# A change to a kernel

A Trainium2 kernel in Tile for eight cores. Each change is traced through the code before it is run; then its result is given, and at the end why.

## The inputs

From the reference program:

~~~python
kernel_name = 'mk_flamingo_gated_d2_seqx_r4_65e72b'
~~~

The reference program's inputs, by name, type and shape, before any split over the cores:

~~~text
x: bfloat16 [16, 256, 256]
ctx_1024: bfloat16 [16, 256, 256]
g_xattn: bfloat16 [2]
g_ffn: bfloat16 [2]
L0_ffn_w_gate: bfloat16 [704, 256]
L0_ffn_w_up: bfloat16 [704, 256]
L0_ffn_w_down: bfloat16 [256, 704]
L1_ffn_w_fc: bfloat16 [1024, 256]
L1_ffn_b_fc: bfloat16 [1024]
L1_ffn_w_proj: bfloat16 [256, 1024]
L1_ffn_b_proj: bfloat16 [256]
~~~

## The kernel

This version passes the check below. Parts that the changes do not touch are left out, as marked.

~~~python
import numpy as np
import ml_dtypes
from concourse import mybir
A = mybir.AluOpType
F = mybir.ActivationFunctionType
AX = mybir.AxisListType
dt = mybir.dt
f32, bf, f16, u16, u32, i32 = dt.float32, dt.bfloat16, dt.float16, dt.uint16, dt.uint32, dt.int32
RANKS = ("core_a", "core_b", "hbm")
WS = 64.0
HS = 1.0 / 16
KMAX = 361.0
def input_shard_spec():
    return {
        "x": (RANKS, None, None),
        "ctx_1024": (RANKS, None, None),
        "L0_ffn_w_gate": (RANKS, None),
        "L0_ffn_w_up": (RANKS, None),
        "L0_ffn_w_down": (RANKS, None),
        "L1_ffn_w_fc": (RANKS, None),
        "L1_ffn_w_proj": (RANKS, None),
    }
def constants():
# ... lines 24 to 33 left out
    sin = np.concatenate([-np.sin(fr), np.sin(fr)], 1)
    cs = np.stack([cos, sin], 1).reshape(2, 128, 2, 16).transpose(1, 0, 2, 3)
    cs = np.concatenate([cs.reshape(128, 64), 16.0 * cs.reshape(128, 64)], 1).astype(np.float16)
    slope = 4.0 * 2.0 ** (-8.0 * np.arange(1, 17) / 16.0)
    s1 = slope.astype(bfn)
    s2 = (slope - s1.astype(np.float64)).astype(bfn)
    s3 = (slope - s1.astype(np.float64) - s2.astype(np.float64)).astype(bfn)
    qa = np.zeros((128, 16, 32), bfn)
    qa[:, :, 16], qa[:, :, 17], qa[:, :, 18] = s1, s2, s3
    ka = np.zeros((128, 2, 16, 32), bfn)
    kp = (tok - 255.0).reshape(2, 128).T[:, :, None, None]
    ka[:, :, :, 16:19] = kp.astype(bfn)
    ka[:, :, :, 19] = 1.0
    eye = np.eye(128)
    idf = eye.astype(np.float16)
    idb = np.concatenate([eye, -eye], 1).astype(bfn)
    one = np.ones((128, 128), bfn)
    one[0] = 1.0 / 16
    w = lambda v: np.ascontiguousarray(v).view(np.uint16).reshape(128, -1)
    c0 = np.concatenate([w(lt), w(idf)], 1)
    c1 = np.concatenate([w(cs), w(idb), w(one)], 1)
    return np.ascontiguousarray(c0), np.ascontiguousarray(c1), np.concatenate([w(qa), w(qa), w(ka)], 1)
TP = ((2.0, 2.7, 5.8, 2.0, 0.7, 0.7, 6.3, 2.1, 2.1, 6.6, 9.5, 8.5), (6.4, 0.5, 8.4, 6.8, 9.3, 2.9, 5.8, 5.8, 5.8, 5.8, 5.3, 0.1), (2.9, 6.1, 6.1, 3.5, 5.1, 5.3, 8.3, 5.3, 4.1, 6.5, 3.8, -0.8), (8.4, 1.3, 2.6, 4.3, 9.0, 6.1, 6.2, 5.0, 6.1, 7.1, 6.3, 8.9))
GM = 0.3
OP = {'w0': 1.0, 'g': 9.0, 'g0': 3.7, 'a0': 9.6, 'a1': 1.5, 'wd': 2.2, 'wl': 3.6, 'kv0': 6.8, 'kv1': 9.2}
class Op:
    def __init__(self, choices, after=None, tag=None, aset=None):
        self.choices, self.after, self.tag, self.aset = choices, after, tag, aset
def interleave(chains, engines, slots, events, filler=None):
    free = {e: 0.0 for e in engines}
    aset = [None]
    slots = {k: [0.0] * n for k, n in slots.items()}
    class C:
        pass
    live = []
    for pri, g in chains:
        c = C()
        c.g, c.pri, c.t, c.eng, c.lab = g, pri, 0.0, None, {}
        c.req = next(g)
        live.append(c)
    def advance(c, val=None):
        try:
            c.req = c.g.send(val)
        except StopIteration:
            live.remove(c)
    end = 0.0
    while live:
        best = []
        moved = False
        for c in list(live):
            r = c.req
# ... lines 85 to 117 left out
            elif r[0] == "set":
                events[r[1]] = c.t + r[2]
                advance(c)
                moved = True
            elif r[0] == "wait":
                if r[1] in events:
                    if events[r[1]] > c.t:
# ... lines 125 to 150 left out
    return max([end] + list(events.values()))
def v1(n):
    return ("V", 0.06 + n * 0.00104)
def v2(n):
    return ("V", 0.06 + n * 0.00052)
def v4(n):
    return ("V", 0.06 + n * 0.00026)
def g1(n):
    return ("G", 0.1 + n * 0.0022)
def sa(n):
    return ("S", 0.05 + n * 0.00084)
def pe(n, k=1):
    return ("T", 0.015 * k + n * 0.00047)
def kernel(tc, ins, outs):
    nc = tc.nc
    out = outs[0]
    V, S, G, T = nc.vector, nc.scalar, nc.gpsimd, nc.tensor
# ... lines 168 to 171 left out
    with tc.sbuf_pool(name="per", bufs=1) as P, tc.sbuf_pool(name="wk", bufs=2) as W, tc.sbuf_pool(name="ch", bufs=4) as CH, tc.sbuf_pool(name="wq", bufs=1) as W1, \
            tc.psum_pool(name="banks", bufs=7) as QS, tc.psum_pool(name="warm", bufs=1) as QW:
        xb = [P.tile([128, 2, 256], bf, name=f"xb{b}") for b in range(2)]
        cb = [P.tile([128, 2, 256], bf, name=f"cb{b}") for b in range(2)]
        gu = P.tile([88, 2, 256], bf, name="gu")
        dn = P.tile([64, 352], bf, name="dn")
        fp = P.tile([128, 2, 256], bf, name="fp")
        k0 = P.tile([128, 640], u16, name="k0")
        k1 = P.tile([128, 128 + 384], u16, name="k1")
        qk = [P.tile([128, 2048], u16, name=f"qk{b}") for b in range(2)]
        va = [P.tile([128, 2, 16, 17], bf, name=f"va{b}") for b in range(2)]
        gt = P.tile([128, 4], bf, name="gt")
        tg = P.tile([128, 4], f32, name="tg")
        bias = P.tile([1, 1024], bf, name="bias")
        bias1 = P.tile([33, 256], bf, name="bias1")
        wall0 = P.tile([128, 8, 352], f16, name="wall0")
        walld = P.tile([128, 8, 192], f16, name="walld")
        wall1 = P.tile([128, 8, 512], bf, name="wall1")
        ev = [P.tile([128, 8, 256 + (c == 0)], bf, name=f"ev{c}") for c in range(4)]
        nc.sync.dma_start(out=gu[:, 0, :], in_=ins["L0_ffn_w_gate"][:, :])
        nc.scalar.dma_start(out=gu[:, 1, :], in_=ins["L0_ffn_w_up"][:, :])
        nc.sync.dma_start(out=cb[0][:], in_=ins["ctx_1024"][0].rearrange("(t p) d -> p t d", p=128))
        nc.scalar.dma_start(out=xb[0][:], in_=ins["x"][0].rearrange("(t p) d -> p t d", p=128))
        nc.sync.dma_start(out=k0[:], in_=d_c0[:, :])
        nc.scalar.dma_start(out=gt[:, 0:2], in_=ins["g_xattn"][None, :].broadcast_to([128, 2]))
        nc.scalar.dma_start(out=gt[:, 2:4], in_=ins["g_ffn"][None, :].broadcast_to([128, 2]))
        for f in range(2):
            nc.sync.dma_start(out=dn[32 * f:32 * f + 32, :], in_=ins["L0_ffn_w_down"][:, 352 * f:352 * f + 352])
        nc.sync.dma_start(out=cb[1][:], in_=ins["ctx_1024"][1].rearrange("(t p) d -> p t d", p=128))
        nc.sync.dma_start(out=xb[1][:], in_=ins["x"][1].rearrange("(t p) d -> p t d", p=128))
        nc.sync.dma_start(out=k1[:], in_=d_c1[:, :])
        nc.sync.dma_start(out=qk[0][:], in_=d_c2[:, :])
# ... lines 204 to 210 left out
        idf = k0[:, 512:640].bitcast(f16)
        cs = k1[:, 0:64].bitcast(f16).rearrange("p (t a e) -> p t a e", t=2, a=2)
        cq = k1[:, 64:128].bitcast(f16).rearrange("p (t a e) -> p t a e", t=2, a=2)
        qa = [qk[c // 2][:, 512 * (c % 2):512 * (c % 2) + 512].bitcast(bf).rearrange("p (h e) -> p h e", h=16) for c in range(4)]
        ka = [qk[b][:, 1024:2048].bitcast(bf).rearrange("p (t h e) -> p t h e", t=2, h=16) for b in range(2)]
        idb = k1[:, 128:256].bitcast(bf)
        nid = k1[:, 256:384].bitcast(bf)
        one = k1[:, 384:512].bitcast(bf)
        mh = P.tile([128, 1], f32, name="mh")
        V.memset(mh[:], -0.5)
        events = {"gu": 2.5, "c0": 3.2, "x0": 3.6, "k0": 4.2, "g": 5.0, "dn": 5.5, "c1": 6.0, "x1": 6.5, "k1": 7.0, "fp": 8.5, "qk0": 8.5, "qk1": 11.0}
        tags = {"u": 3, "d": 3, "M_x": 4, "q_x": 5, "qq": 1, "xq": 6, "sq": 2, "sg": 1, "up": 3, "h": 2, "a_h": 3, "M_h": 4, "hq": 5, "hT": 6, "qn": 3, "qm1": 4, "qm2": 5,
                "qT": 6, "PT0": 1, "PT1": 2, "o": 3, "d3": 3, "y3": 5, "xT3": 6, "M3": 4, "g": 1, "y1": 2, "M1": 4, "hT1": 6}
        def tl(shape, dtp, name):
            if name in tags:
                return CH.tile(shape, dtp, name=name, tag=f"ch{tags[name]}")
            return (W if name in ("c2", "km1", "km2", "ka") else CH).tile(shape, dtp, name=name)
        def cp(e, o, i):
            if e is S:
                S.activation(o, i, F.Copy)
            else:
                e.tensor_copy(o, i)
        tgd = P.tile([128, 1], f32, name="tgd")
        xs = P.tile([128, 12, 257], f32, name="xs")
        G.memset(xs[:, :, 256], (256 * 1e-5) ** 0.5)
        x1 = [xs[:, c, 0:256] for c in range(4)]
        x2 = [xs[:, 4 + c, 0:256] for c in range(4)]
        x3 = [xs[:, 8 + c, 0:256] for c in range(4)]
        kT = [P.tile([128, 4, 256], bf, name=f"kT{b}") for b in range(2)]
        fin = [P.tile([128, 256 + (c == 0)], bf, name=f"fin{c}") for c in range(4)]
        km = P.tile([128, 2], f32, name="km")
        sums = [P.tile([128, 4], f32, name=f"sums{c}") for c in range(4)]
        w0 = P.tile([128, 352], f16, name="w0")
        wd0 = P.tile([128, 192], f16, name="wd0")
        w1 = P.tile([128, 512], bf, name="w1")
        wg = wall0[:].rearrange("p r (m c n) -> p r m c n", m=2, c=2)
        wd = walld[:].rearrange("p r (c f n) -> p r c f n", c=3, f=2)
        wf = wall1[:, :, 0:256].rearrange("p r (c n) -> p r c n", c=2)
        wp = wall1[:, :, 256:512].rearrange("p r (c q n) -> p r c q n", c=2, q=4)
        shared = [wall0[:], walld[:], wall1[:]] + [e[:] for e in ev]
        groups = [list(range(8))]
        def store(c):
            b, t = divmod(c, 2)
            ov = out.rearrange("(r b) s d -> b s r d", b=2)[b, 128 * t:128 * t + 128]
            nc.sync.dma_start(out=ov, in_=ev[c][:, :, 0:256])
        def chains(cc):
            def gather(i, dst, src):
                cc.remote_dma_broadcast_einops(dst[:], src[:], remote_sem=cc.sems[i], repeat="R p f -> S p R f")
                cc.wait_inc(cc.sems[i], 16, acquire=[dst[:]])
            def fp4w(src, dst, p, m, nb, key):
                n = m * 16 * nb
                am = W1.tile([128, m, nb], f32, name=f"am_{key}")
                yield Op([v1(n)])
                V.tensor_reduce(out=am[0:p], in_=src.rearrange("p m j b -> p m b j"), axis=AX.X, op=A.max, apply_absolute_value=True)
                yield Op([v1(m * nb)], tag="am")
                V.tensor_scalar(out=am[0:p], in0=am[0:p], scalar1=1.0 / 6.0, scalar2=1e-12, op0=A.mult, op1=A.max)
                iv = W1.tile([128, m, nb], f32, name=f"iv_{key}")
                yield Op([("V", m * nb * .0083)])
# ... lines 269 to 271 left out
                a = W1.tile([128, m, 16, nb], f32, name=f"a_{key}")
                M = W1.tile([128, m, 16, nb], f32, name=f"M_{key}")
                q = W1.tile([128, m, 16, nb], f16, name=f"q_{key}")
                s16 = W1.tile([128, m, nb], f16, name=f"s16_{key}")
# ... lines 276 to 278 left out
                def both(i, f, after):
                    for h in range(m):
                        e = yield Op([v1(k), g1(k)], after=[f"{after}{h}" if i != "a" else "iv0"], tag=f"{i}{h}")
                        f(e, h)
# ... lines 283 to 293 left out
            def ch_w0():
                yield ("wait", "gu")
                guq = P.tile([88, 2, 256], f16, name="guq")
                yield from fp4w(gu[:].rearrange("p m (b j) -> p m j b", j=16), guq[:].rearrange("p m (j b) -> p m j b", j=16), 88, 2, 16, "gu")
                yield ("wait", "k0")
                yield ("+", "QS", 1)
                yield Op([pe(352, 4)])
                pt = QS.tile([128, 4, 256], f16, name="sm")
                for m in range(2):
                    for c in range(2):
                        T.transpose(pt[:, 2 * m + c, 0:88], guq[:, m, 128 * c:128 * c + 128], idf[0:88, 0:88])
                yield Op([sa(352)])
                S.activation(w0[:].rearrange("p (m n) -> p m n", m=4), pt[:, :, 0:88], F.Copy)
                yield ("-", "QS", 1)
                yield Op([("G", 1.0)])
                gather(0, wall0, w0)
                yield ("set", "w0", 4.0)
            def ch_wd():
                yield Op([("G", .1)])
                G.memset(wd0[96:128, 128:192], 0.0)
                yield ("wait", "dn")
                dnq = P.tile([64, 352], f16, name="dnq")
                yield from fp4w(dn[:, None, :].rearrange("p m (b j) -> p m j b", j=16), dnq[:, None, :].rearrange("p m (j b) -> p m j b", j=16), 64, 1, 22, "dn")
                yield ("+", "QS", 1)
                yield Op([pe(192, 3)])
                pt = QS.tile([128, 3, 64], f16, name="sm")
                for c in range(3):
                    n = min(128, 352 - 128 * c)
                    T.transpose(pt[0:n, c, :], dnq[:, 128 * c:128 * c + n], idf[0:64, 0:64])
                v = wd0[:].rearrange("p (c n) -> p c n", c=3)
                yield Op([sa(256)])
                S.activation(v[:, 0:2], pt[:, 0:2], F.Copy)
                S.activation(v[0:96, 2], pt[0:96, 2], F.Copy)
                yield ("-", "QS", 1)
                yield ("set", "wd0", 0.0)
            def ch_wl():
                yield ("wait", "fp")
                ab = W1.tile([128, 2, 8], bf, name="ab_w")
                yield Op([v1(512)])
                V.tensor_reduce(out=ab[:], in_=fp[:].rearrange("p m (b j) -> p m b j", j=32), axis=AX.X, op=A.max, apply_absolute_value=True)
                yield Op([v1(16)])
                V.tensor_scalar(out=ab[:].bitcast(u16), in0=ab[:].bitcast(u16), scalar1=0x7F80, scalar2=None, op0=A.bitwise_and)
                M = W1.tile([128, 2, 16, 8], bf, name="M_w")
                yield Op([v4(256)])
                V.tensor_scalar(out=M[:], in0=ab[:, :, None, :].broadcast_to([128, 2, 16, 8]), scalar1=2.0 ** -126, scalar2=24.0, op0=A.max, op1=A.mult)
                y = W1.tile([128, 2, 32, 8], bf, name="y_w")
                yield Op([v1(512)])
                V.tensor_tensor(out=y[:], in0=fp[:].rearrange("p m (b j) -> p m j b", j=32), in1=M[:, :, 0:1, :].broadcast_to([128, 2, 32, 8]), op=A.add)
                yield ("+", "QS", 1)
                yield Op([pe(1024, 6)])
                pt = QS.tile([128, 2, 2, 128], f32, name="sm")
                for m in range(2):
                    T.matmul(pt[:, m], lhsT=M[:, m], rhs=nid[:, None, :].broadcast_to([128, 2, 128]), start=True, stop=False)
                    for c in range(2):
                        T.matmul(pt[:, m, c], lhsT=y[:, m, 16 * c:16 * c + 16, :], rhs=idb, start=False, stop=c == 1)
                yield Op([sa(512)])
                S.activation(w1[:, 0:512], pt[:].rearrange("p m c n -> p (m c n)"), F.Copy)
                yield ("-", "QS", 1)
                yield ("set", "w1p", 0.0)
            def ch_g():
                yield ("wait", "wd0")
                yield Op([("G", 1.0)])
                gather(1, walld, wd0)
                yield ("set", "wd", 3.5)
                yield ("wait", "w1p")
                yield Op([("G", 1.0)])
                gather(2, wall1, w1)
                yield ("set", "w1", 5.0)
            def ch_g0():
                yield ("wait", "g")
                yield Op([sa(4)], aset="e")
                S.activation(tg[:], gt[:], F.Tanh)
                yield Op([("G", 0.2)])
                G.tensor_scalar(out=tgd[:], in0=tg[:, 2:3], scalar1=1.0 / (WS * HS), scalar2=None, op0=A.mult)
                yield ("set", "tg", 0.0)
            def ch_a(b):
                yield ("wait", f"c{b}")
                c2 = tl([128, 2, 256], f32, "c2")
                yield Op([sa(512)])
                S.activation(c2[:], cb[b][:], F.Square)
                yield ("wait", "k0")
                yield ("+", "QS", 1)
                yield Op([pe(768 * 4, 3)])
                r = QS.tile([128, 2, 256], f32, name="sm")
                rr[b] = r
                T.matmul(r[:, 0], lhsT=lt[:, 0], rhs=c2[:, 0], start=True, stop=True)
                T.matmul(r[:, 1], lhsT=lt[:, 1], rhs=c2[:, 0], start=True, stop=False)
                T.matmul(r[:, 1], lhsT=lt[:, 0], rhs=c2[:, 1], start=False, stop=True)
                yield ("set", f"r{b}", 0.0)
                yield ("wait", f"u{2 * b}")
                yield ("wait", f"u{2 * b + 1}")
                yield ("-", "QS", 1)
                cv = c2[:].rearrange("p t (h e) -> p (t h) e", e=16)
                yield ("wait", "w1")
                for k in (8, 4, 2, 1):
                    yield Op([g1(32 * k)])
                    G.tensor_tensor(out=cv[:, :, 0:k], in0=cv[:, :, 0:k], in1=cv[:, :, k:2 * k], op=A.add)
                yield Op([v1(32)])
                V.tensor_reduce(out=km[:, b:b + 1], in_=cv[:, :, 0], axis=AX.X, op=A.max)
                yield ("set", f"ks{b}", 0.0)
            rr = [None, None]
            def ch_kv(b):
                yield ("wait", f"c{b}")
                yield ("wait", f"qk{b}")
                ch = cb[b][:].rearrange("p t (h e) -> p t h e", h=16)
                m1 = tl([128, 2, 16, 16], bf, "km1")
                m2 = tl([128, 2, 16, 16], bf, "km2")
                for t in range(2):
                    e = yield Op([("G", .63), ("V", .2)])
                    e.tensor_tensor(out=m1[:, t], in0=ch[:, t], in1=cs[:, t, 0, None, :].broadcast_to([128, 16, 16]), op=A.mult)
                    e = yield Op([("G", .39), ("V", .14)])
                    e.tensor_tensor(out=m2[:, t, :, 0:8], in0=ch[:, t, :, 8:16], in1=cs[:, t, 1, None, 0:8].broadcast_to([128, 16, 8]), op=A.mult)
                    e = yield Op([("G", .39), ("V", .14)])
                    e.tensor_tensor(out=m2[:, t, :, 8:16], in0=ch[:, t, :, 0:8], in1=cs[:, t, 1, None, 8:16].broadcast_to([128, 16, 8]), op=A.mult)
                    e = yield Op([("G", .6), ("V", .2)])
                    e.tensor_tensor(out=ka[b][:, t, :, 0:16], in0=m1[:, t], in1=m2[:, t], op=A.add)
                yield Op([("G", .14)])
                G.memset(va[b][:, :, :, 16], 1.0)
                e = yield Op([("G", .55), ("S", .55)])
                cp(e, va[b][:, :, :, 0:16], ch)
                yield ("+", "QS", 1)
                yield Op([pe(1024, 8)])
                pt = QS.tile([128, 4, 256], bf, name="sm")
                for t in range(2):
                    sv = ka[b][:, t].rearrange("p h e -> p (h e)")
                    for c in range(4):
                        T.transpose(pt[:, c, 128 * t:128 * t + 128], sv[:, 128 * c:128 * c + 128], idb)
                yield Op([sa(1024)])
                S.activation(kT[b][:], pt[:], F.Copy)
                yield ("-", "QS", 1)
                yield ("set", f"kv{b}", 0.0)
            def ch_tile(c):
                b, t = divmod(c, 2)
                xv = xb[b][:, t]
                yield ("wait", f"x{b}")
                sm0 = tl([128, 1], f32, "sm0")
                xs = tl([128, 256], bf, "sq")
                yield Op([("S", .41)], tag="sum")
                S.activation(xs[:], xv, F.Identity, accum_out=sm0[:])
                nm, rs = yield from stats(xv, sm0[:], "a")
                rg = tl([128, 1], f32, "rg")
                yield ("wait", "tg")
                yield Op([("G", .26)])
                G.tensor_scalar(out=rg[:], in0=rs, scalar1=tg[:, 0:1], scalar2=16.0, op0=A.mult, op1=A.mult)
                yield ("wait", f"r{b}")
                u = tl([128, 256], f32, "u")
                yield Op([("V", .4)])
                V.scalar_tensor_tensor(out=u[:], in0=xv, scalar=nm, in1=rr[b][:, t], op0=A.add, op1=A.mult)
                yield ("set", f"u{c}", 0.0)
                yield Op([("V", .4)], tag="sum")
                V.scalar_tensor_tensor(out=x1[c].rearrange("p (j b) -> p b j", j=16), in0=u[:].rearrange("p (b j) -> p b j", j=16), scalar=rg[:],
                                       in1=xv.rearrange("p (b j) -> p b j", j=16), op0=A.mult, op1=A.add, accum_out=sums[c][:, 0:1])
                yield ("set", f"x1_{c}", 0.0)
                yield ("pri", TP[c][1])
                yield from stage_bx(c)
                yield ("wait", "w0")
                yield ("pri", TP[c][3])
                yield from stage_bf(c)
                yield ("wait", f"kv{b}")
                yield ("pri", TP[c][6])
                yield from stage_c(c)
                yield ("wait", "w1")
                yield ("pri", TP[c][9])
                yield from stage_d(c)
                if c == 0:
                    yield ("wait", "ks0")
                    yield ("wait", "ks1")
                    yield Op([("G", .2)])
                    G.tensor_tensor(out=fin[0][:, 256:257], in0=km[:, 0:1], in1=km[:, 1:2], op=A.add)
                yield Op([("G", 1.0)])
                gather(3 + c, ev[c], fin[c])
                yield ("set", f"s{c}", 0.3)
                yield ("wait", f"s{c}")
                yield Op([("D", 1.5)])
                yield ("set", f"e{c}", 1.2)
                yield ("wait", f"e{c}")
                store(c)
                yield Op([("D", 1.6)])
                yield ("set", f"out{c}", 1.4)
            others = {"w0": ch_w0(), "g": ch_g(), "g0": ch_g0(), "a0": ch_a(0), "a1": ch_a(1), "wd": ch_wd(), "wl": ch_wl(), "kv0": ch_kv(0), "kv1": ch_kv(1)}
            return [(OP[k], v) for k, v in others.items()] + [(TP[c][0], ch_tile(c)) for c in range(4)]
        def stats(xv, sm, key):
            n = 256 if key == "a" else 257
            sq = tl([128, 257], bf, "sq")
            ss = tl([128, 1], f32, f"ss_{key}")[:]
            yield Op([("S", .41)], tag="ss")
            S.activation(sq[:, 0:n], xv, F.Square, accum_out=ss)
            nm = tl([128, 1], f32, f"nm_{key}")
            yield Op([("G", .17)], tag="nm", after=["sum"])
            G.tensor_scalar(out=nm[:], in0=sm, scalar1=-1.0 / 256, scalar2=None, op0=A.mult)
            ve = tl([128, 1], f32, f"ve_{key}")
            yield Op([("G", .34)], after=["ss", "nm"])
            G.tensor_scalar(out=ve[:], in0=sm, scalar1=nm[:], scalar2=ss, op0=A.mult, op1=A.add)
            if n == 256:
                yield Op([("G", .17)])
                G.tensor_scalar(out=ve[:], in0=ve[:], scalar1=256 * 1e-5, scalar2=None, op0=A.add)
            rs = tl([128, 1], f32, f"rs_{key}")
            yield Op([("G", .52)], tag="rs")
            G.tensor_tensor(out=rs[:], in0=ve[:], in1=mh[:], op=A.pow)
            return nm[:], rs[:]
        xT0 = [None] * 4
        def stage_bx(c):
            x = x1[c]
            nm, rs = yield from stats(xs[:, c], sums[c][:, 0:1], "b")
            d = tl([128, 16, 16], f32, "d")
            e = yield Op([("V", .26), ("S", .4)], after=["nm"])
            if e is S:
                S.activation(d[:].rearrange("p j b -> p (j b)"), x, F.Identity, bias=nm)
            else:
                V.tensor_scalar(out=d[:].rearrange("p j b -> p (j b)"), in0=x, scalar1=nm, scalar2=None, op0=A.add)
            am = tl([128, 16], f32, "am_x")
            yield Op([v1(256)], tag="amx")
            V.tensor_reduce(out=am[:], in_=d[:].rearrange("p j b -> p b j"), axis=AX.X, op=A.max, apply_absolute_value=True)
            yield Op([v1(70)], after=["amx", "rs"])
            V.tensor_scalar(out=am[:], in0=am[:], scalar1=rs, scalar2=6e-12 / 16, op0=A.mult, op1=A.max)
            yield ("pri", TP[c][2])
            iv = tl([128, 16], f32, "iv_x")
            yield Op([v1(100)])
            V.reciprocal(iv[:], am[:])
            yield Op([v1(70)])
            V.tensor_scalar(out=iv[:], in0=iv[:], scalar1=rs, scalar2=6.0, op0=A.mult, op1=A.mult)
            e = yield Op([v1(256), g1(256)])
            e.tensor_tensor(out=d[:], in0=d[:], in1=iv[:, None, :].broadcast_to([128, 16, 16]), op=A.mult)
            E = tl([128, 16, 16], f32, "M_x")
            yield Op([v2(256)])
            V.tensor_scalar(out=E[:].bitcast(u32), in0=d[:].bitcast(u32), scalar1=0x7F800000, scalar2=None, op0=A.bitwise_and)
            M = tl([128, 16, 16], f16, "q_x")
            yield Op([v2(256)])
            V.tensor_scalar(out=M[:], in0=E[:], scalar1=1.0, scalar2=768.0, op0=A.max, op1=A.mult)
            s16 = tl([128, 16], f16, "s16_x")
            q = tl([128, 16, 16], f16, "qq")
            e = yield Op([v1(256), g1(256)], tag="qa")
            e.tensor_tensor(out=q[:], in0=d[:], in1=M[:], op=A.add)
            yield Op([("G", 0.21)], after=["amx"], tag="s16")
            G.tensor_scalar(out=s16[:], in0=am[:], scalar1=16.0 / 6.0, scalar2=None, op0=A.mult)
            yield Op([v2(256)], after=["qa"])
            V.tensor_tensor(out=q[:], in0=q[:], in1=M[:], op=A.subtract)
            xq = tl([128, 256], f16, "xq")
            yield Op([v2(256)])
            V.tensor_tensor(out=xq[:].rearrange("p (j b) -> p j b", j=16), in0=q[:], in1=s16[:, None, :].broadcast_to([128, 16, 16]), op=A.mult)
            yield ("+", "QS", 1)
            yield Op([pe(256, 2)])
            pt = QS.tile([128, 2, 128], f16, name="sm")
            for k in range(2):
                T.transpose(pt[:, k], xq[:, 128 * k:128 * k + 128], idf)
            xT0[c] = P.tile([128, 2, 128], f16, name=f"xT0_{c}")
            e = yield Op([v2(256), sa(256)])
            cp(e, xT0[c][:], pt[:])
            yield ("-", "QS", 1)
        def stage_bf(c):
# ... lines 544 to 546 left out
            def gate_up(hf):
                ps[hf] = [QS.tile([128, 512], f32, name="sm") for _ in range(2)]
                for m in range(2):
                    yield Op([pe(704, 2)], tag=f"p{hf}{m}", after=[])
                    for k in range(2):
                        T.matmul(ps[hf][m][:, 0:352], lhsT=xT0[c][:, k], rhs=wg[:, 4 * hf:4 * hf + 4, m, k, :], start=k == 0, stop=k == 1)
# ... lines 553 to 596 left out
            M = tl([128, 2, 16, 22], f16, "M_h")
# ... lines 598 to 608 left out
            yield ("pri", TP[c][5])
            yield ("wait", "wd")
            yield ("+", "QS", 1)
            yield Op([pe(768, 6)], tag="hTp")
            pt = QS.tile([128, 2, 3, 128], f16, name="sm")
# ... lines 614 to 625 left out
            pd = QS.tile([128, 256], f32, name="sm")
# ... lines 627 to 634 left out
        def transp_q(c):
            pt = QS.tile([128, 4, 128], bf, name="sm")
            sv = qa[c].rearrange("p h e -> p (h e)")
            for k in range(4):
                T.transpose(pt[:, k], sv[:, 128 * k:128 * k + 128], idb)
            return pt
        def stage_c(c, exact=False):
# ... lines 642 to 656 left out
            if exact:
                qT = tl([128, 4, 128], bf, "qT")
                V.tensor_copy(qT[:], transp_q(c)[:])
                for kk in range(2):
                    for pr in range(2):
                        for hh in range(2):
                            ps = QS.tile([128, 2, 256], f32, name="sm")
# ... lines 664 to 676 left out
            po = QS.tile([128, 16, 17], f32, name="sm")
            pss = [None] * 8
            def scores(i):
                kk, r = i // 4, 32 * (i % 4)
                yield Op([pe(600, 8)], after=["qT"], tag=f"s{i // 2}")
                for u in range(2):
                    pss[i + u] = QS.tile([128, 2, 2, 128], f32, name="sm")
                for ki in range(2):
                    for kt in range(2):
                        for u in range(2):
                            T.matmul(pss[i + u][:, ki, kt], lhsT=kT[b][r + 32 * u:r + 32 * u + 32, 2 * kk + ki, 128 * kt:128 * kt + 128], rhs=qT[r + 32 * u:r + 32 * u + 32, 2 * kk + ki, :], start=True, stop=True)
# ... lines 688 to 690 left out
            for i in range(8):
                kk, r = i // 4, 32 * (i % 4)
                PT = tl([128, 2, 2, 128], bf, f"PT{i % 2}")
# ... lines 694 to 721 left out
        def stage_d(c):
# ... lines 723 to 728 left out
            V.tensor_reduce(out=ex[:], in_=d[:].rearrange("p j b -> p b j"), axis=AX.X, op=A.max, apply_absolute_value=True)
            yield Op([v1(8)])
            V.tensor_scalar(out=ex[:].bitcast(u32), in0=ex[:].bitcast(u32), scalar1=0x7F800000, scalar2=None, op0=A.bitwise_and)
            M = tl([128, 16, 8], bf, "M3")
            yield Op([v2(128)])
            V.tensor_scalar(out=M[:], in0=ex[:, None, :].broadcast_to([128, 16, 8]), scalar1=2.0 ** -126, scalar2=24.0, op0=A.max, op1=A.mult)
            y = tl([128, 32, 8], bf, "y3")
            e = yield Op([v1(256), g1(256)])
            e.tensor_tensor(out=y[:], in0=d[:], in1=M[:, 0:1, :].broadcast_to([128, 32, 8]), op=A.add)
            yield ("+", "QS", 1)
            yield Op([pe(512, 3)])
            pt = QS.tile([128, 2, 128], f32, name="sm")
            T.matmul(pt[:], lhsT=M[:], rhs=nid[:, None, :].broadcast_to([128, 2, 128]), start=True, stop=False)
            for k in range(2):
                T.matmul(pt[:, k], lhsT=y[:, 16 * k:16 * k + 16, :], rhs=idb, start=False, stop=k == 1)
            xT = tl([128, 2, 128], bf, "xT3")
            e = yield Op([v1(256), sa(256)], tag="xT")
            cp(e, xT[:], pt[:])
            yield ("-", "QS", 1)
            g = tl([128, 4, 32, 8], bf, "g")
            yield ("+", "QS", 2)
            ph = [QS.tile([128, 512], f32, name="sm") for _ in range(2)]
            yield Op([pe(1024, 2)], after=[])
            for hf in range(2):
                T.matmul(ph[hf][:], lhsT=one[0:1], rhs=bias[0:1, 512 * hf:512 * hf + 512], start=True, stop=False)
            for hf in range(2):
                yield Op([pe(1024, 2)], tag=f"ph{hf}", after=["xT"] if hf == 0 else ["ph0"])
                for k in range(2):
                    T.matmul(ph[hf][:], lhsT=xT[:, k], rhs=wf[:, 4 * hf:4 * hf + 4, k, 0:128], start=False, stop=k == 1)
            for hf in range(2):
                yield Op([sa(512)], after=[f"ph{hf}"], aset="g")
                S.activation(g[:, 2 * hf:2 * hf + 2].rearrange("p q j b -> p q b j"), ph[hf][:].rearrange("p (q b j) -> p q b j", q=2, j=32), F.Gelu, scale=16.0)
                yield ("-", "QS", 1)
            yield ("pri", TP[c][10])
            e1 = tl([128, 4, 8], bf, "e1")
            yield Op([v1(1024)])
            V.tensor_reduce(out=e1[:], in_=g[:].rearrange("p q j b -> p q b j"), axis=AX.X, op=A.max, apply_absolute_value=True)
            yield Op([v1(32)])
            V.tensor_scalar(out=e1[:].bitcast(u16), in0=e1[:].bitcast(u16), scalar1=0x7F80, scalar2=None, op0=A.bitwise_and)
            M1 = tl([128, 4, 16, 8], bf, "M1")
            yield Op([v4(512)], tag="M1")
            V.tensor_scalar(out=M1[:], in0=e1[:, :, None, :].broadcast_to([128, 4, 16, 8]), scalar1=2.0 ** -126, scalar2=24.0, op0=A.max, op1=A.mult)
            y1 = tl([128, 4, 32, 8], bf, "y1")
            yield Op([v2(1024)], tag="y1")
            V.tensor_tensor(out=y1[:], in0=g[:], in1=M1[:, :, 0:1, :].broadcast_to([128, 4, 32, 8]), op=A.add)
            yield ("+", "QS", 2)
            pq = [QS.tile([128, 2, 2, 128], f32, name="sm") for _ in range(2)]
            yield Op([pe(1024, 4)], after=["M1"])
            for q in range(4):
                T.matmul(pq[q // 2][:, q % 2], lhsT=M1[:, q], rhs=nid[:, None, :].broadcast_to([128, 2, 128]), start=q % 2 == 0, stop=False)
            yield ("pri", TP[c][11])
            hT = tl([128, 4, 2, 128], bf, "hT1")
            for u in range(2):
                yield Op([pe(512, 4)], after=["y1"], tag=f"pq{u}")
                for q in (2 * u, 2 * u + 1):
                    for k in range(2):
                        T.matmul(pq[u][:, q % 2, k], lhsT=y1[:, q, 16 * k:16 * k + 16, :], rhs=idb, start=False, stop=q % 2 + k == 2)
            for u in range(2):
                e = yield Op([sa(512), v1(512)], after=[f"pq{u}"], tag=f"hT{u}")
                cp(e, hT[:, 2 * u:2 * u + 2], pq[u][:])
                yield ("-", "QS", 1)
            yield ("+", "QS", 1)
            pd = QS.tile([128, 256], f32, name="sm")
            yield Op([pe(256, 1)], after=[])
            T.matmul(pd[:], lhsT=one[32:33], rhs=bias1[32:33, :], start=True, stop=False)
            for u in range(2):
                yield Op([pe(1024, 4)], after=[f"hT{u}"])
                for q in (2 * u, 2 * u + 1):
                    for k in range(2):
                        T.matmul(pd[:], lhsT=hT[:, q, k], rhs=wp[:, :, k, q, :], start=False, stop=q + k == 4)
            yield Op([("V", .4)])
            V.scalar_tensor_tensor(out=fin[c][:, 0:256].rearrange("p (b j) -> p b j", j=32), in0=pd[:].rearrange("p (b j) -> p b j", j=32), scalar=tg[:, 3:4],
                                   in1=x3[c].rearrange("p (j b) -> p b j", j=32), op0=A.mult, op1=A.add)
            yield ("-", "QS", 1)
        engines = {"V": V, "S": S, "G": G, "T": T, "D": None}
        slots = {"QS": 7}
        ET = mybir.EngineType
        with tc.collective(replica_groups=groups, shared_outs=shared, sems=7) as cc:
            zero = P.tile([128, 512], bf, name="zero")
            V.memset(zero[:], 0.0)
            wps = QW.tile([128, 512], f32, name="wps")
            def filler():
                T.matmul(wps[:], lhsT=zero[:, 0:128], rhs=zero[:], start=True, stop=True)
            with tc.manual_schedule(engines={ET.DVE, ET.Activation, ET.Pool, ET.PE}):
                interleave(chains(cc), engines, slots, events, filler)
        kf = P.tile([128, 1], bf, name="kf")
        V.tensor_reduce(out=kf[:], in_=ev[0][:, :, 256], axis=AX.X, op=A.max)
        pt = QS.tile([128, 128], f32, name="sm")
        T.matmul(pt[0:1, :], lhsT=kf[:], rhs=idb, start=True, stop=True)
        kx = P.tile([1, 1], f32, name="kx")
        V.tensor_reduce(out=kx[:], in_=pt[0:1, :], axis=AX.X, op=A.max)
        ki = P.tile([1, 1], i32, name="ki")
        V.tensor_scalar(out=ki[:], in0=kx[:], scalar1=KMAX, scalar2=None, op0=A.is_gt)
# ... lines 822 to 824 left out
                def redo():
                    yield from stage_c(c, True)
                    yield from stage_d(c)
# ... lines 828 to 833 left out
~~~

## The check

Each version is built for the chip and then run in the instruction-level simulator with its race detector on. The run must end, and the outputs must be finite and agree with the reference within bounds. A version can fail by a data race, a semaphore race, a deadlock, NaN or inf, wrong values, a read of memory that it has not written, or a refusal by the build. The simulator fills memory that was never written with NaN and refuses most reads of bytes that still belong to an earlier tile. Tile gives a tile its slot at its first write; tiles of one tag take their slots in the order in which the code first writes them, while other ready work may be reordered; a deadlock over slots is found when the kernel is built. The race detector takes semaphore waits and drains, with what follows from them, as order. Queue order serves between TensorE's matmuls and transposes, except in the row-tile case below; on another engine it does not order a compute instruction's write after an earlier compute instruction's read, whatever the distance. It also counts as data races, when nothing orders them, two engines on one PSUM bank and 32-partition quadrant, reads included; two matmuls from different row tiles of one tiling mode into one bank and quadrant; and two Pool instructions in which different Q7 cores both read or both write the same 16 partitions, the cores being counted from each operand's start partition. A wait on an engine's compute instruction covers its earlier compute instructions. Most reads of SBUF or PSUM bytes last written under another tensor's name are refused, padding included.

## Change 1, to the kernel above

~~~diff
--- before.py
+++ after.py
@@ -53,9 +53,9 @@
     c0 = np.concatenate([w(lt), w(idf)], 1)
     c1 = np.concatenate([w(cs), w(idb), w(one)], 1)
     return np.ascontiguousarray(c0), np.ascontiguousarray(c1), np.concatenate([w(qa), w(qa), w(ka)], 1)
-TP = ((2.0, 2.7, 5.8, 2.0, 0.7, 0.7, 6.3, 2.1, 2.1, 6.6, 9.5, 8.5), (6.4, 0.5, 8.4, 6.8, 9.3, 2.9, 5.8, 5.8, 5.8, 5.8, 5.3, 0.1), (2.9, 6.1, 6.1, 3.5, 5.1, 5.3, 8.3, 5.3, 4.1, 6.5, 3.8, -0.8), (8.4, 1.3, 2.6, 4.3, 9.0, 6.1, 6.2, 5.0, 6.1, 7.1, 6.3, 8.9))
+TP = ((1, 1, 1, 1, 1, 1, 1, 1, 1, 1, 1, 1), (1.1, 1.1, 1.1, 1.1, 1.1, 1.1, 1.1, 1.1, 1.1, 1.1, 1.1, 1.1), (3, 3, 3, 3, 3, 3, 3, 3, 3, 3, 3, 3), (3.1, 3.1, 3.1, 3.1, 3.1, 3.1, 3.1, 3.1, 3.1, 3.1, 3.1, 3.1))
 GM = 0.3
-OP = {'w0': 1.0, 'g': 9.0, 'g0': 3.7, 'a0': 9.6, 'a1': 1.5, 'wd': 2.2, 'wl': 3.6, 'kv0': 6.8, 'kv1': 9.2}
+OP = {"w0": 0, "g": 0.1, "g0": 0.2, "a0": 0.3, "a1": 2.5, "wd": 1.05, "wl": 2.2, "kv0": 2, "kv1": 2.3, "s0": 1, "s1": 1.5}
 class Op:
     def __init__(self, choices, after=None, tag=None, aset=None):
         self.choices, self.after, self.tag, self.aset = choices, after, tag, aset
@@ -216,15 +216,15 @@
         idb = k1[:, 128:256].bitcast(bf)
         nid = k1[:, 256:384].bitcast(bf)
         one = k1[:, 384:512].bitcast(bf)
-        mh = P.tile([128, 1], f32, name="mh")
+        mh = P.tile([128, 2], f32, name="mh")
         V.memset(mh[:], -0.5)
         events = {"gu": 2.5, "c0": 3.2, "x0": 3.6, "k0": 4.2, "g": 5.0, "dn": 5.5, "c1": 6.0, "x1": 6.5, "k1": 7.0, "fp": 8.5, "qk0": 8.5, "qk1": 11.0}
         tags = {"u": 3, "d": 3, "M_x": 4, "q_x": 5, "qq": 1, "xq": 6, "sq": 2, "sg": 1, "up": 3, "h": 2, "a_h": 3, "M_h": 4, "hq": 5, "hT": 6, "qn": 3, "qm1": 4, "qm2": 5,
-                "qT": 6, "PT0": 1, "PT1": 2, "o": 3, "d3": 3, "y3": 5, "xT3": 6, "M3": 4, "g": 1, "y1": 2, "M1": 4, "hT1": 6}
+                "qT": 6, "PT0": 1, "PT1": 2, "o": 3, "d3": 3, "gm": 3, "y3": 5, "xT3": 6, "M3": 4, "g": 1, "y1": 2, "M1": 4, "hT1": 6}
         def tl(shape, dtp, name):
             if name in tags:
                 return CH.tile(shape, dtp, name=name, tag=f"ch{tags[name]}")
-            return (W if name in ("c2", "km1", "km2", "ka") else CH).tile(shape, dtp, name=name)
+            return (W if name in ("c2",) else CH).tile(shape, dtp, name=name)
         def cp(e, o, i):
             if e is S:
                 S.activation(o, i, F.Copy)
@@ -237,6 +237,9 @@
         x2 = [xs[:, 4 + c, 0:256] for c in range(4)]
         x3 = [xs[:, 8 + c, 0:256] for c in range(4)]
         kT = [P.tile([128, 4, 256], bf, name=f"kT{b}") for b in range(2)]
+        kb = [P.tile([128, 2, 16, 32], bf, name=f"kb{b}") for b in range(2)]
+        for b in range(2):
+            V.memset(kb[b][:], 0.0)
         fin = [P.tile([128, 256 + (c == 0)], bf, name=f"fin{c}") for c in range(4)]
         km = P.tile([128, 2], f32, name="km")
         sums = [P.tile([128, 4], f32, name=f"sums{c}") for c in range(4)]
@@ -396,52 +399,72 @@
                 yield ("wait", f"c{b}")
                 yield ("wait", f"qk{b}")
                 ch = cb[b][:].rearrange("p t (h e) -> p t h e", h=16)
-                m1 = tl([128, 2, 16, 16], bf, "km1")
-                m2 = tl([128, 2, 16, 16], bf, "km2")
                 for t in range(2):
                     e = yield Op([("G", .63), ("V", .2)])
-                    e.tensor_tensor(out=m1[:, t], in0=ch[:, t], in1=cs[:, t, 0, None, :].broadcast_to([128, 16, 16]), op=A.mult)
+                    e.tensor_tensor(out=ka[b][:, t, :, 0:16], in0=ch[:, t], in1=cs[:, t, 0, None, :].broadcast_to([128, 16, 16]), op=A.mult)
                     e = yield Op([("G", .39), ("V", .14)])
-                    e.tensor_tensor(out=m2[:, t, :, 0:8], in0=ch[:, t, :, 8:16], in1=cs[:, t, 1, None, 0:8].broadcast_to([128, 16, 8]), op=A.mult)
+                    e.tensor_tensor(out=kb[b][:, t, :, 0:8], in0=ch[:, t, :, 8:16], in1=cs[:, t, 1, None, 0:8].broadcast_to([128, 16, 8]), op=A.mult)
                     e = yield Op([("G", .39), ("V", .14)])
-                    e.tensor_tensor(out=m2[:, t, :, 8:16], in0=ch[:, t, :, 0:8], in1=cs[:, t, 1, None, 8:16].broadcast_to([128, 16, 8]), op=A.mult)
-                    e = yield Op([("G", .6), ("V", .2)])
-                    e.tensor_tensor(out=ka[b][:, t, :, 0:16], in0=m1[:, t], in1=m2[:, t], op=A.add)
-                yield Op([("G", .14)])
+                    e.tensor_tensor(out=kb[b][:, t, :, 8:16], in0=ch[:, t, :, 0:8], in1=cs[:, t, 1, None, 8:16].broadcast_to([128, 16, 8]), op=A.mult)
+                yield ("+", "QS", 2)
+                yield Op([pe(2048, 16)], tag="kp")
+                pt = [QS.tile([128, 2, 2, 128], f32, name="sm") for _ in range(2)]
+                for u in range(2):
+                    for i in range(2):
+                        for t in range(2):
+                            for z in range(2):
+                                T.matmul(pt[u][:, i, t], lhsT=(ka, kb)[z][b][:, t].rearrange("p h e -> p (h e)")[:, 256 * u + 128 * i:256 * u + 128 * i + 128], rhs=idb,
+                                         start=i + t + z == 0, stop=i + t + z == 3)
+                for u in range(2):
+                    e = yield Op([sa(512), v1(512)], after=["kp"], tag=f"kc{u}")
+                    cp(e, kT[b][:, 2 * u:2 * u + 2], pt[u][:].rearrange("p i t n -> p i (t n)"))
+                    yield ("-", "QS", 1)
+                yield Op([("G", .14)], after=[])
                 G.memset(va[b][:, :, :, 16], 1.0)
-                e = yield Op([("G", .55), ("S", .55)])
+                e = yield Op([("G", .55), ("S", .55)], after=[], tag="va")
                 cp(e, va[b][:, :, :, 0:16], ch)
-                yield ("+", "QS", 1)
-                yield Op([pe(1024, 8)])
-                pt = QS.tile([128, 4, 256], bf, name="sm")
+                yield ("set", f"kv{b}", 0.0)
+            nma = [P.tile([128, 2], f32, name=f"nma{b}") for b in range(2)]
+            rga = [P.tile([128, 2], f32, name=f"rga{b}") for b in range(2)]
+            def ch_s(b):
+                yield ("wait", f"x{b}")
+                sm = tl([128, 2], f32, "sm0")
+                ss = tl([128, 2], f32, "ss0")
                 for t in range(2):
-                    sv = ka[b][:, t].rearrange("p h e -> p (h e)")
-                    for c in range(4):
-                        T.transpose(pt[:, c, 128 * t:128 * t + 128], sv[:, 128 * c:128 * c + 128], idb)
-                yield Op([sa(1024)])
-                S.activation(kT[b][:], pt[:], F.Copy)
-                yield ("-", "QS", 1)
-                yield ("set", f"kv{b}", 0.0)
+                    sq = tl([128, 257], bf, "sq")
+                    yield Op([("S", .41)], after=[], tag="sum")
+                    S.activation(sq[:, 0:256], xb[b][:, t], F.Identity, accum_out=sm[:, t:t + 1])
+                for t in range(2):
+                    sq = tl([128, 257], bf, "sq")
+                    yield Op([("S", .41)], after=[], tag="ss")
+                    S.activation(sq[:, 0:256], xb[b][:, t], F.Square, accum_out=ss[:, t:t + 1])
+                yield Op([("G", .17)], after=["sum"])
+                G.tensor_scalar(out=nma[b][:], in0=sm[:], scalar1=-1.0 / 256, scalar2=None, op0=A.mult)
+                ve = tl([128, 2], f32, "ve0")
+                yield Op([("G", .12)], tag="ve")
+                G.tensor_tensor(out=ve[:], in0=sm[:], in1=nma[b][:], op=A.mult)
+                yield Op([("G", .17)])
+                G.tensor_scalar(out=ve[:], in0=ve[:], scalar1=256 * 1e-5, scalar2=None, op0=A.add)
+                yield Op([("G", .12)], after=["ve", "ss"])
+                G.tensor_tensor(out=ve[:], in0=ve[:], in1=ss[:], op=A.add)
+                rs = tl([128, 2], f32, "rs0")
+                yield Op([("G", .65)])
+                G.tensor_tensor(out=rs[:], in0=ve[:], in1=mh[:], op=A.pow)
+                yield ("wait", "tg")
+                yield Op([("G", .23)])
+                G.tensor_scalar(out=rga[b][:], in0=rs[:], scalar1=tg[:, 0:1], scalar2=16.0, op0=A.mult, op1=A.mult)
+                yield ("set", f"rg{b}", 0.0)
             def ch_tile(c):
                 b, t = divmod(c, 2)
                 xv = xb[b][:, t]
-                yield ("wait", f"x{b}")
-                sm0 = tl([128, 1], f32, "sm0")
-                xs = tl([128, 256], bf, "sq")
-                yield Op([("S", .41)], tag="sum")
-                S.activation(xs[:], xv, F.Identity, accum_out=sm0[:])
-                nm, rs = yield from stats(xv, sm0[:], "a")
-                rg = tl([128, 1], f32, "rg")
-                yield ("wait", "tg")
-                yield Op([("G", .26)])
-                G.tensor_scalar(out=rg[:], in0=rs, scalar1=tg[:, 0:1], scalar2=16.0, op0=A.mult, op1=A.mult)
+                yield ("wait", f"rg{b}")
                 yield ("wait", f"r{b}")
                 u = tl([128, 256], f32, "u")
                 yield Op([("V", .4)])
-                V.scalar_tensor_tensor(out=u[:], in0=xv, scalar=nm, in1=rr[b][:, t], op0=A.add, op1=A.mult)
+                V.scalar_tensor_tensor(out=u[:], in0=xv, scalar=nma[b][:, t:t + 1], in1=rr[b][:, t], op0=A.add, op1=A.mult)
                 yield ("set", f"u{c}", 0.0)
                 yield Op([("V", .4)], tag="sum")
-                V.scalar_tensor_tensor(out=x1[c].rearrange("p (j b) -> p b j", j=16), in0=u[:].rearrange("p (b j) -> p b j", j=16), scalar=rg[:],
+                V.scalar_tensor_tensor(out=x1[c].rearrange("p (j b) -> p b j", j=16), in0=u[:].rearrange("p (b j) -> p b j", j=16), scalar=rga[b][:, t:t + 1],
                                        in1=xv.rearrange("p (b j) -> p b j", j=16), op0=A.mult, op1=A.add, accum_out=sums[c][:, 0:1])
                 yield ("set", f"x1_{c}", 0.0)
                 yield ("pri", TP[c][1])
@@ -470,26 +493,22 @@
                 store(c)
                 yield Op([("D", 1.6)])
                 yield ("set", f"out{c}", 1.4)
-            others = {"w0": ch_w0(), "g": ch_g(), "g0": ch_g0(), "a0": ch_a(0), "a1": ch_a(1), "wd": ch_wd(), "wl": ch_wl(), "kv0": ch_kv(0), "kv1": ch_kv(1)}
+            others = {"w0": ch_w0(), "g": ch_g(), "g0": ch_g0(), "a0": ch_a(0), "a1": ch_a(1), "wd": ch_wd(), "wl": ch_wl(), "kv0": ch_kv(0), "kv1": ch_kv(1), "s0": ch_s(0), "s1": ch_s(1)}
             return [(OP[k], v) for k, v in others.items()] + [(TP[c][0], ch_tile(c)) for c in range(4)]
         def stats(xv, sm, key):
-            n = 256 if key == "a" else 257
             sq = tl([128, 257], bf, "sq")
             ss = tl([128, 1], f32, f"ss_{key}")[:]
             yield Op([("S", .41)], tag="ss")
-            S.activation(sq[:, 0:n], xv, F.Square, accum_out=ss)
+            S.activation(sq[:], xv, F.Square, accum_out=ss)
             nm = tl([128, 1], f32, f"nm_{key}")
             yield Op([("G", .17)], tag="nm", after=["sum"])
             G.tensor_scalar(out=nm[:], in0=sm, scalar1=-1.0 / 256, scalar2=None, op0=A.mult)
             ve = tl([128, 1], f32, f"ve_{key}")
             yield Op([("G", .34)], after=["ss", "nm"])
             G.tensor_scalar(out=ve[:], in0=sm, scalar1=nm[:], scalar2=ss, op0=A.mult, op1=A.add)
-            if n == 256:
-                yield Op([("G", .17)])
-                G.tensor_scalar(out=ve[:], in0=ve[:], scalar1=256 * 1e-5, scalar2=None, op0=A.add)
             rs = tl([128, 1], f32, f"rs_{key}")
             yield Op([("G", .52)], tag="rs")
-            G.tensor_tensor(out=rs[:], in0=ve[:], in1=mh[:], op=A.pow)
+            G.tensor_tensor(out=rs[:], in0=ve[:], in1=mh[:, 0:1], op=A.pow)
             return nm[:], rs[:]
         xT0 = [None] * 4
         def stage_bx(c):
@@ -756,33 +775,40 @@
                 for k in range(2):
                     T.matmul(ph[hf][:], lhsT=xT[:, k], rhs=wf[:, 4 * hf:4 * hf + 4, k, 0:128], start=False, stop=k == 1)
             for hf in range(2):
-                yield Op([sa(512)], after=[f"ph{hf}"], aset="g")
+                yield Op([sa(512)], after=[f"ph{hf}"], aset="g", tag=f"g{hf}")
                 S.activation(g[:, 2 * hf:2 * hf + 2].rearrange("p q j b -> p q b j"), ph[hf][:].rearrange("p (q b j) -> p q b j", q=2, j=32), F.Gelu, scale=16.0)
                 yield ("-", "QS", 1)
             yield ("pri", TP[c][10])
             e1 = tl([128, 4, 8], bf, "e1")
-            yield Op([v1(1024)])
-            V.tensor_reduce(out=e1[:], in_=g[:].rearrange("p q j b -> p q b j"), axis=AX.X, op=A.max, apply_absolute_value=True)
-            yield Op([v1(32)])
-            V.tensor_scalar(out=e1[:].bitcast(u16), in0=e1[:].bitcast(u16), scalar1=0x7F80, scalar2=None, op0=A.bitwise_and)
+            gm = tl([128, 4, 16, 8], bf, "gm")
             M1 = tl([128, 4, 16, 8], bf, "M1")
-            yield Op([v4(512)], tag="M1")
-            V.tensor_scalar(out=M1[:], in0=e1[:, :, None, :].broadcast_to([128, 4, 16, 8]), scalar1=2.0 ** -126, scalar2=24.0, op0=A.max, op1=A.mult)
             y1 = tl([128, 4, 32, 8], bf, "y1")
-            yield Op([v2(1024)], tag="y1")
-            V.tensor_tensor(out=y1[:], in0=g[:], in1=M1[:, :, 0:1, :].broadcast_to([128, 4, 32, 8]), op=A.add)
-            yield ("+", "QS", 2)
-            pq = [QS.tile([128, 2, 2, 128], f32, name="sm") for _ in range(2)]
-            yield Op([pe(1024, 4)], after=["M1"])
-            for q in range(4):
-                T.matmul(pq[q // 2][:, q % 2], lhsT=M1[:, q], rhs=nid[:, None, :].broadcast_to([128, 2, 128]), start=q % 2 == 0, stop=False)
-            yield ("pri", TP[c][11])
             hT = tl([128, 4, 2, 128], bf, "hT1")
+            pq = [None] * 2
             for u in range(2):
-                yield Op([pe(512, 4)], after=["y1"], tag=f"pq{u}")
-                for q in (2 * u, 2 * u + 1):
+                z = slice(2 * u, 2 * u + 2)
+                e = yield Op([v2(256), g1(256)], after=[f"g{u}"], tag=f"m{u}")
+                e.tensor_tensor(out=gm[:, z], in0=g[:, z, 0:16], in1=g[:, z, 16:32], op=A.abs_max)
+                yield Op([v2(128)], after=[f"m{u}"], tag=f"m{u}")
+                V.tensor_tensor(out=gm[:, z, 0:8], in0=gm[:, z, 0:8], in1=gm[:, z, 8:16], op=A.max)
+                yield Op([v1(128)], after=[f"m{u}"], tag=f"m{u}")
+                V.tensor_reduce(out=e1[:, z], in_=gm[:, z, 0:8].rearrange("p q j b -> p q b j"), axis=AX.X, op=A.max)
+                yield Op([v1(16)], after=[f"m{u}"], tag=f"m{u}")
+                V.tensor_scalar(out=e1[:, z].bitcast(u16), in0=e1[:, z].bitcast(u16), scalar1=0x7F80, scalar2=None, op0=A.bitwise_and)
+                yield Op([v4(256)], after=[f"m{u}"], tag=f"M{u}")
+                V.tensor_scalar(out=M1[:, z], in0=e1[:, z, None, :].broadcast_to([128, 2, 16, 8]), scalar1=2.0 ** -126, scalar2=24.0, op0=A.max, op1=A.mult)
+                yield Op([v2(512)], after=[f"M{u}"], tag=f"y{u}")
+                V.tensor_tensor(out=y1[:, z], in0=g[:, z], in1=M1[:, z, 0:1, :].broadcast_to([128, 2, 32, 8]), op=A.add)
+                yield ("+", "QS", 1)
+                pq[u] = QS.tile([128, 2, 2, 128], f32, name="sm")
+                yield Op([pe(1024, 6)], after=[f"y{u}"], tag=f"pq{u}")
+                for q in range(2):
+                    T.matmul(pq[u][:, q], lhsT=M1[:, 2 * u + q], rhs=nid[:, None, :].broadcast_to([128, 2, 128]), start=q == 0, stop=False)
+                for q in range(2):
                     for k in range(2):
-                        T.matmul(pq[u][:, q % 2, k], lhsT=y1[:, q, 16 * k:16 * k + 16, :], rhs=idb, start=False, stop=q % 2 + k == 2)
+                        T.matmul(pq[u][:, q, k], lhsT=y1[:, 2 * u + q, 16 * k:16 * k + 16, :], rhs=idb, start=False, stop=q + k == 2)
+                if u == 0:
+                    yield ("pri", TP[c][11])
             for u in range(2):
                 e = yield Op([sa(512), v1(512)], after=[f"pq{u}"], tag=f"hT{u}")
                 cp(e, hT[:, 2 * u:2 * u + 2], pq[u][:])
~~~

### Trace

1. The hunks, in order.
 - `TP`, `OP`: new priorities, and keys `s0`, `s1`.
 - `mh`: [128,1] becomes [128,2].
 - `tags`: `"gm": 3`. `tl`: only `c2` stays in pool W, so `km1`, `km2` go.
 - `kb[0..1]`: new persistent [128,2,16,32] bf tiles, zeroed by V.
 - `ch_kv`: first product into `ka`, second into `kb`, 16 matmuls into two f32 banks, two copies to `kT`; `va` work moved after them.
 - `nma`, `rga`, `ch_s(b)`: layer-norm statistics for both tiles of a batch, [128,2] wide. `ch_tile`: its statistics removed; waits on `rg{b}`.
 - `others`: adds the `s0`, `s1` chains. `stats`: always 257 columns, `mh[:, 0:1]`.
 - `stage_d`: abs-max tree over halves through `gm`; per-half `e1`, `M1`, `y1`, `pq`.

2. Priorities. `return [(OP[k], v) for k, v in others.items()]` looks up w0, g, g0, a0, a1, wd, wl, kv0, kv1, s0, s1; all eleven are in the new `OP`. `TP[c]` has 12 entries for each c, and the highest printed index is 11. The priorities change the order in which `interleave` emits ops; its core lines are left out and are not guessed at. A bad effect could come through slots, taken up in steps 8 and 9.

3. `kb` coverage. Does a matmul read unwritten bytes? `V.memset(kb[b][:], 0.0)` covers all 1024 elements per partition. Products then fill columns 0:8 and 8:16 of each head for t=0 and t=1, so 16:32 stay 0. For `ka[b]`, the tile is `qk[b][:, 1024:2048]`, 1024 u16 words = 2*16*32. It is loaded from `d_c2`, whose `ka` part holds zeros, positions in 16:19 and 1.0 in 19. The printed DMA is for `qk[0]`; that for `qk[1]` is among left-out lines, and the old transposes of `ka[b]` already relied on the same bytes. The overwritten columns are 0:16, as the old add did. Every byte read is written under its own name.

4. `kT` values. Loop: u=0,i=0,t=0,z=0 has `start` true, writes `pt[0][:,0,0]` from `ka` columns 0:128; z=1 adds `kb` columns 0:128. Middle: u=0,i=1,t=0,z=0 writes without start. Last: u=1,i=1,t=1,z=1, columns 256+128=384:512, `stop` true. Each `pt[u]` is 2*2*128 = 512 f32 = 2 KiB, one bank, and all 128 partitions are written. The question is whether regions 2 to 4 pick up stale sums, since only the first matmul starts. The Trainium skill's PSUM page says the first-matmul flag clears the bits of the entire bank over the written quadrants, and that a later matmul without it overwrites where the bit is clear and adds where set. So z=0 overwrites and z=1 adds, with no second start to wipe the first. With `idb` the identity, out = (ka+kb) transposed. The chunk index is 2u+i, and `kT[b][:, 2*u:2*u+2]` receives `[128,2,(t n)=256]`, equal to the old `pt[:, c, 128*t...]` layout. Rounding is one step fewer than before. Values agree.

5. Bank conflicts in that block. Could S copy one bank while T writes it? Both banks are filled in one Op; the copies read `pt[u][:]`, which Tile orders after all its writers. S on `pt[0]` and V on `pt[1]` touch different banks, since two live tiles of QS never share one. V or S reading f32 PSUM into bf SBUF is a legal access, and the operands have full 128 partitions, so there is only one row tile.
   Moving `va` to `after=[]` leaves its writes emitted before `("set", f"kv{b}")`, and `stage_c` starts after that event. Closed.

6. `ch_s`. For t=0,1 S writes `sm[:, t:t+1]`, then `ss[:, t:t+1]`; both columns are written before G reads `sm[:]` and `ss[:]`. Arithmetic: nma = -s/256; ve = s*nma = -s²/256; + 256e-5; + ss. That is the old s*nm + ss + 256e-5. `pow` takes in1 `mh[:]` [128,2], memset whole. `rga` = rs*tg0*16, as the old `rg`. `nma[b][:, t:t+1]` and `rga[b][:, t:t+1]` are f32 [128,1] scalars written before `("set", f"rg{b}")`, hence before the readers are traced. Pool on Pool: each operand starts at partition 0, so a core stays on its own 16 partitions. Adjacent columns of `sm` are distinct bytes.
   The old local `xs = tl(...)` in `ch_tile` is gone; `stage_bx` always used the outer `xs`. The removed `x{b}` wait is implied by `rg{b}`, and real DMA ordering comes from tile dependencies.

7. `stats`. Remaining printed call: key "b" with `xs[:, c]`, 257 wide, column 256 being the memset sqrt(256e-5). Its square supplies the eps, so dropping the `n == 256` branch loses nothing here. Calls or `mh` uses in the left-out parts of stage_bf, stage_c and stage_d cannot be checked; key "a" has lost its printed caller.

8. Tags in CH, 4 slots each. Does `gm` on ch3 lock? Within a chain, `d3` (ch3) is last read when `y` is made, before `g`; `gm` first appears after the Gelu ops. So one ch3 tile per chain is live there, at most four over four tile chains. Size: `gm` is 4*16*8*2 = 1024 B, equal to `u` at 256*4.
   `ch_s` adds `sq` users on ch2. Could four holders (`h`, `PT1`, `y1`) starve one? Tiles 2 and 3 cannot pass `rg1` before `ch_s(1)` has emitted its `sq` writes, so at most tiles 0 and 1 hold. Each `sq` has a single accessor and is freed at once; no cycle. `sm0`, `ss0`, `ve0`, `rs0` have two instances in four slots.

9. QS counts. `ch_kv`: +2 then two -1. `stage_d`: +1 at u=0, +1 at u=1, then two -1; balanced. The new hold-and-wait is `pq[0]` held while u=1 asks for one. Four tile chains holding one each leave three of seven, so a one-slot request is served. The `ch_a` holds end after `u` ops that need no PSUM: u0 needs `rg0` and `r0`, and `rg0` needs only `tg` and x0. What `stage_c` holds beside `po` is left out, so the new priorities leave a small unseen possibility of a stall.

10. `stage_d` values. u=0: z=0:2; gm = max(|g[j]|,|g[j+16]|) for j in 0:16. In place: gm[0:8] = max(gm[0:8], gm[8:16]), same elements for in0 and out. Reduce `[128,2,8,8]` over j gives `e1[:, z]` [128,2,8]. All values are non-negative after abs_max, so a plain max equals the old absolute reduce. u=1: z=2:4, bytes disjoint from u=0. `M1[:, z]`, `y1[:, z]` are written before their matmuls; `lhsT=M1[:, 2*u+q]` gives q = 0,1 then 2,3.
    Bank: `start=q == 0` on the first M matmul clears the bits; q=1 overwrites clear columns, then `y1` matmuls add; `stop=q + k == 2` is the last. The result is unchanged.
    `abs_max` on Pool is possible through `g1(256)`; operands are SBUF bf16. The Trainium skill does not say which ALU ops Pool's TENSOR_TENSOR takes. Nothing printed shows a refusal.

11. Space. `kb` adds 2*2048 = 4096 B per partition; `km1`, `km2` gave back 2*2*1024 = 4096 B. `nma` and `rga` are four small tiles, against the dropped `nm_a` and `rg` tags. Growth is nil.

12. Weighing. No certain fault appears in values, coverage, banks or slots. The riskiest new access is the two-matmul sum into one bank with a single start; `start=i + t + z == 0` with bits cleared bank-wide closes it. Residual doubts are the Pool `abs_max` op and the unseen scheduler under flat priorities. The forecast is a pass.

Verdict before the run: it passes the check (chance of passing: 77 in 100).

### Result

The version was refused by the build.

~~~text
AssertionError: tensor_tensor on nc.gpsimd: abs_max with in0 dt.bfloat16, in1 dt.bfloat16 and out dt.bfloat16 has no Pool-engine datapath: with a floating-point out the Pool engine runs only pow, or add, subtract and mult on floating-point inputs (neuron-cc: NCC_IBIR766 "the Pool engine only supports pow/add/subtract/mult for float TensorTensor", or NCC_IXCG966 / NCC_IXCG083 when in0 is a 32- or 64-bit integer); use nc.vector.tensor_tensor
~~~

## Trying a fix

The message names a tensor_tensor on nc.gpsimd with op abs_max, both inputs and the output bf16. For a tensor_tensor with a floating-point result the Pool engine takes only pow, or add, subtract and mult on floating-point inputs. The only printed abs_max is in `stage_d`: `e.tensor_tensor(out=gm[:, z], in0=g[:, z, 0:16], in1=g[:, z, 16:32], op=A.abs_max)`. Change 1 added it behind `yield Op([v2(256), g1(256)], ...)`, so `interleave` may return G as `e`, and did so at least once. Step 10 raised the question and let it pass. The repair has to keep this fold off Pool whatever the priorities are. Offering V alone does that and keeps the tree by halves. The other printed Pool tensor_tensor calls are add, mult or pow, so none repeats the slip.

~~~diff
--- before.py
+++ after.py
@@ -788,6 +788,6 @@
             for u in range(2):
                 z = slice(2 * u, 2 * u + 2)
-                e = yield Op([v2(256), g1(256)], after=[f"g{u}"], tag=f"m{u}")
-                e.tensor_tensor(out=gm[:, z], in0=g[:, z, 0:16], in1=g[:, z, 16:32], op=A.abs_max)
+                yield Op([v2(256)], after=[f"g{u}"], tag=f"m{u}")
+                V.tensor_tensor(out=gm[:, z], in0=g[:, z, 0:16], in1=g[:, z, 16:32], op=A.abs_max)
                 yield Op([v2(128)], after=[f"m{u}"], tag=f"m{u}")
                 V.tensor_tensor(out=gm[:, z, 0:8], in0=gm[:, z, 0:8], in1=gm[:, z, 8:16], op=A.max)
~~~

The fold can now be emitted only on V, the engine that the message itself recommends, so this refusal cannot recur. Values, tiles and space stay the same. The emission order from `interleave` shifts, because V takes work that G had taken. The refusal stopped the build early, so a slot deadlock under the flat priorities or a race in the new `ch_kv` or `ch_s` could still show. A pass is more likely than not. Chance of passing: 82 in 100.

The patched version stopped with an error in the simulator.

~~~text
concourse.bass_interp.WorkerFailure: Worker process crashed during simulation: 2 (exit code 1), 4 (exit code 1), 8 (exit code 1)
Worker 2 raised NotImplementedError: DVE TensorTensor wait:S[Activation_88]>=63 out=[dt.bfloat16@gm_1078_set:[[512, 128], [1, 256]]] in=[dt.bfloat16@g_1048_set:[[1024, 128], [256, 2], [1, 128]], dt.bfloat16@g_1048_set+128:[[1024, 128], [256, 2], [1, 128]]] op=AluOpType.abs_max  update:S[DVE_88]++1 layer=timed_kernel: abs_max has no VectorE implementation on trn2 (neuron-cc rejects it); use GpSimd
(The other workers' errors are in this exception's `raised`, and on stderr.)
~~~

### A second try, on top of the first

The first try closed the Pool refusal, as the version now builds, but its patch fell short: the operation itself has no home on V. Worker 2's message names a DVE TensorTensor with op abs_max, out `gm` of 256 elements and two inputs from `g`, 128 elements apart, and says that it has no VectorE implementation on trn2. These are `g[:, z, 0:16]` and `g[:, z, 16:32]`, 16*8 = 128 apart, with `z` the first half. The message's advice, GpSimd, is what the first message refused for bf16. The fold must therefore avoid abs_max on either engine. A bitwise_and of `g` with 0x7FFF clears each bf16 sign, and an ordinary max then folds the halves. `y1[:, z]` has the needed shape and is written only afterwards, so it can hold the magnitudes without new space.

~~~diff
--- before.py
+++ after.py
@@ -789,5 +789,7 @@
                 z = slice(2 * u, 2 * u + 2)
                 yield Op([v2(256)], after=[f"g{u}"], tag=f"m{u}")
-                V.tensor_tensor(out=gm[:, z], in0=g[:, z, 0:16], in1=g[:, z, 16:32], op=A.abs_max)
+                V.tensor_scalar(out=y1[:, z].bitcast(u16), in0=g[:, z].bitcast(u16), scalar1=0x7FFF, scalar2=None, op0=A.bitwise_and)
+                yield Op([v2(256)], after=[f"m{u}"], tag=f"m{u}")
+                V.tensor_tensor(out=gm[:, z], in0=y1[:, z, 0:16], in1=y1[:, z, 16:32], op=A.max)
                 yield Op([v2(128)], after=[f"m{u}"], tag=f"m{u}")
                 V.tensor_tensor(out=gm[:, z, 0:8], in0=gm[:, z, 0:8], in1=gm[:, z, 8:16], op=A.max)
~~~

The mask has the form of the printed mask on `e1`, and the max that of the next fold, so both should be supported. The magnitudes are exact and nonnegative, so `e1` is as intended. `y1` takes its ch2 slot a few V instructions earlier, when its chain needs no other ch2 tile, and its later overwrite is a tracked dependency. The main doubt is a race or wrong value elsewhere in the change that the simulator had not reached. Chance of passing: 82 in 100.

The patched version passed the check.

The run confirms that the mask and the ordinary max are accepted on V and that the change otherwise meets the check; nothing ran on a chip. The patch cures the fault, since no abs_max is left. It gives up the Pool choice for the fold, adds one V instruction per half, and makes `y1` wait for its ch2 slot before the fold. The tree by halves stays, and no other printed place needs mending.

## Why change 1 failed

Two rules decide the case, and both come from the messages. With a floating-point output, Pool's tensor_tensor runs only pow, or add, subtract and mult on floating-point inputs. On trn2, a VectorE tensor_tensor has no abs_max at all. The first refusal hid the second fault. Its advice to use `nc.vector.tensor_tensor` holds for Pool's limit and does not promise that the Vector engine has the operation. So no choice in `Op([v2(256), g1(256)])` could have run this line.

Before the change these lines were safe because the absolute value was taken inside `V.tensor_reduce(..., op=A.max, apply_absolute_value=True)`, a reduce pinned to V, and not by a two-input ALU operation.

On a chip. The build refuses this version, so no program exists and nothing reaches a chip.

The trace in hindsight. Step 10 reached the exact line and left it open: "`abs_max` on Pool is possible through `g1(256)`; operands are SBUF bf16." It then ended without a finding, and step 12 kept the point as a residual doubt under a forecast of a pass. The doubt was confined to Pool. That the Vector engine has a tensor_tensor abs_max was taken for granted, in the trace and again in the first try.

The printed code gave a warning: every other visible tensor_tensor open to `G` uses add, mult or pow, so this was the only one with a max-type operation on floats. Wherever else the printed code needs a largest magnitude, it uses a reduce with `apply_absolute_value=True`. These are hints; the limits themselves come from the messages.

Step 9's "unseen possibility of a stall" was not borne out: the patched version keeps the same priorities and the `pq[0]` hold, and it built and ran. Step 11's finding on space was not contradicted: the patched version keeps `kb`, `nma`, `rga` and the new statistics tiles, and it built. Step 4's "Rounding is one step fewer than before" is false, though harmless: before, the two products and their sum were each rounded to bf16, and now the two products are rounded into `ka` and `kb` and their f32 sum is rounded in the copy to `kT`, so there are three roundings either way.

To carry over. When a change offers a tensor_tensor to both Vector and Pool through an engine choice, check the ALU operation on each engine apart. On floats Pool's tensor_tensor takes only pow, add, subtract and mult. A bfloat16 tensor_tensor max must be pinned to Vector, and a bfloat16 tensor_tensor abs_max runs on neither: clear the sign bits first and then take the max, or use a reduce on Vector with `apply_absolute_value=True`. A message that sends an operation to another engine does not show that the engine has it.
